# A change to a kernel

A Trainium2 kernel in raw Bass. Each change is traced through the code before it is run; then its result is given, and at the end why.

## The inputs

The reference program's inputs, by name, type and shape:

~~~text
x: float32 [8, 512, 512]
ctx_1024: float32 [8, 77, 512]
mask_BxS2_ik0: int32 [8, 77]
mask_BxS2_bk0: bool [8, 77]
L0_xattn_Wq: float32 [512, 512]
L0_xattn_bq: float32 [512]
L0_xattn_Wk: float32 [512, 512]
L0_xattn_bk: float32 [512]
L0_xattn_Wv: float32 [512, 512]
L0_xattn_bv: float32 [512]
L0_xattn_Wo: float32 [512, 512]
L0_xattn_bo: float32 [512]
L0_ffn_slot_init: float32 [64, 512]
L0_ffn_w1: float32 [1024, 256]
L0_ffn_b1: float32 [256]
L0_ffn_w2: float32 [256, 64]
L0_ffn_b2: float32 [64]
L0_ffn_tau: float32 [1]
L0_ffn_Wih: float32 [1536, 512]
L0_ffn_Whh: float32 [1536, 512]
L0_ffn_bih: float32 [1536]
L0_ffn_bhh: float32 [1536]
L0_ffn_wq: float32 [512, 128]
L0_ffn_bq: float32 [128]
L0_ffn_wk: float32 [512, 128]
L0_ffn_bk: float32 [128]
L0_ffn_wv: float32 [512, 512]
L0_ffn_bv: float32 [512]
L0_ffn_ln_g: float32 [512]
L0_ffn_ln_b: float32 [512]
L0_ffn_wvp: float32 [512, 512]
L0_ffn_bvp: float32 [512]
L0_ffn_wo: float32 [512, 512]
L0_ffn_bo: float32 [512]
L1_xattn_ln_x_g: float32 [512]
L1_xattn_ln_x_b: float32 [512]
L1_xattn_ln_l_g: float32 [512]
L1_xattn_ln_l_b: float32 [512]
L1_xattn_Wq: float32 [512, 1024]
L1_xattn_Wkv: float32 [512, 2048]
L1_xattn_Wout: float32 [1024, 512]
L1_xattn_ln_o_g: float32 [512]
L1_xattn_ln_o_b: float32 [512]
L1_ffn_Wg: float32 [8, 512]
L1_ffn_ln_scale: float32 [8, 512]
L1_ffn_ln_bias: float32 [8, 512]
L1_ffn_W1: float32 [8, 512, 128]
L1_ffn_b1: float32 [8, 128]
L1_ffn_W2: float32 [8, 128, 512]
L1_ffn_b2: float32 [8, 512]
~~~

## The kernel

This version passes the check below. Parts that the changes do not touch are left out, as marked.

~~~python
from contextlib import ExitStack
import numpy as np
import concourse.bass as bass
from concourse import mybir
F32 = mybir.dt.float32
F32R = mybir.dt.float32r
I32 = mybir.dt.int32
U32 = mybir.dt.uint32
ALU = mybir.AluOpType
ACT = mybir.ActivationFunctionType
AX = mybir.AxisListType.X
P = 128
EPS = 1e-5
# ... lines 14 to 16 left out
class Signal:
    def __init__(self, sem, orders):
        self.sem, self.known, self.order, self.same = sem, orders.get(sem.name), [], {}
        self.lead, self.reached = False, 0
        orders[sem.name] = self.order
    @property
    def per(self):
        return len(self.known) if self.known else 1
    def mark(self, *name):
        if name not in self.order and not self.lead:
            self.order.append(name)
        return self.sem, 1
    def start(self, engine):
        engine.sem_inc(self.sem, self.per)
    def due(self, engine, *name):
        if self.lead:
            self.lead_up(engine, *name)
    def lead_up(self, engine, *name):
        until = self.ordinal(name) - 1 if name else self.per
        if self.reached:
            engine.wait_ge(self.sem, self.reached)
        if until > self.reached:
            engine.sem_inc(self.sem, until - self.reached)
        self.reached = until + 1
# ... lines 41 to 46 left out
    def at(self, i, *name):
        return self.sem, i * self.per + (self.per + self.ordinal(name))
    def before(self, i, *name):
        return self.sem, i * self.per + self.ordinal(name)
class Stage:
    def __init__(self, nc, ctx, name, orders):
        self.nc, self.ctx, self.name, self.orders = nc, ctx, name, orders
    def sb(self, name, shape, dt=F32):
        return self.ctx.enter_context(self.nc.sbuf_tensor(f"{self.name}_{name}", shape, dt))
    def ps(self, name, shape):
        return self.ctx.enter_context(self.nc.psum_tensor(f"{self.name}_{name}", shape, F32))
    def sem(self, name):
        return self.ctx.enter_context(self.nc.semaphore(f"{self.name}_{name}"))
    def steps(self, name):
        return Signal(self.sem(name), self.orders)
def wait_apart(engine, step, passed):
    engine.wait_ge(*step)
    engine.sem_inc(passed, 1)
def f32(ap):
    return ap.bitcast(F32)
# ... lines 67 to 81 left out
    def on_sync(sp, first=0, end=len(weights)):
# ... lines 83 to 94 left out
    def cut(engine, n=len(weights)):
# ... lines 96 to 99 left out
        self.tiles, self.units = tiles, units
# ... lines 101 to 106 left out
        return self.units[max(m for m in range(len(self.units)) if m % r == n % r)], True
def take(engine, banks, read, i, unit):
    last, earlier = banks.user_before(unit)
    for signal in read:
        if signal.has("read", *last):
            engine.wait_ge(*(signal.before if earlier else signal.at)(i, "read", *last))
def build_layer0(nc, orders, a, x1_s, alphaT_s, si_s):
    B, T, D = a["x"].shape
    SK = a["ctx_1024"].shape[1]
    SKP = SK + SK % 2
    C, NT = D // P, T // P
# ... lines 118 to 121 left out
    NS = a["L0_ffn_slot_init"].shape[0]
# ... lines 123 to 125 left out
    with ExitStack() as ctx:
        st = Stage(nc, ctx, "l0", orders)
        sb, sem = st.sb, st.sem
        pair = lambda name, shape: (sb(name + "_hi", shape, F32R), sb(name + "_lo", shape, F32R))
        ident = sb("ident", [P, P])
        minus_half = sb("minus_half", [P, NT])
        ones = sb("ones", [P, P])
# ... lines 133 to 144 left out
        x1 = sb("x1", [P, NT, D])
        cx = sb("cx", [SK, D])
# ... lines 147 to 149 left out
        stats = sb("stats", [P, NT, 6])
        mv = sb("mv", [P, NT, 2])
        ve = sb("ve", [P, NT])
        rstd = sb("rstd", [P, NT])
        xn = sb("xn", [P, NT, D])
        xT = pair("xT", [P, C, T])
        cT = pair("cT", [P, C, SKP])
# ... lines 157 to 177 left out
        aT = sb("aT", [NS, T])
# ... lines 179 to 181 left out
        bank = [st.ps(f"bank{n}", [P, 512]) for n in range(8)]
        setup = sem("setup")
        passed = sem("passed")
        small = sem("small")
# ... lines 186 to 190 left out
        pe_s, act_s, dve_s, pool_s = (st.steps(n) for n in ("products", "act", "dve", "rstd"))
# ... lines 192 to 197 left out
        rows = lambda w: w.rearrange("(c p) n -> p c n", p=P)
# ... lines 199 to 205 left out
        smalls = [(slots0, a["L0_ffn_slot_init"]), (w1s, rows(a["L0_ffn_w1"][D:2 * D, :])),
# ... lines 207 to 212 left out
        units = [("xT", c) for c in range(C)]
# ... lines 214 to 225 left out
        banks = Banks(bank, units)
        block = ctx.enter_context(nc.Block())
        @block.sync
        def _(sp):
# ... lines 230 to 235 left out
            def load_context(i, last=None):
                one = lambda ap: ap[bass.ds(i, 1)]
# ... lines 238 to 243 left out
            def store(i):
                one = lambda ap: ap[bass.ds(i, 1)]
# ... lines 246 to 267 left out
        def _(pool):
# ... lines 269 to 278 left out
            def invert(i, ln):
                wait_apart(pool, dve_s.at(i, ln, "var"), passed)
                pool_s.due(pool, ln, "ve")
                pool.tensor_scalar(ve[:, :], mv[:, :, 1], EPS, None, ALU.add).then_inc(*pool_s.mark(ln, "ve"))
                pool.wait_ge(*pool_s.at(i, ln, "ve"))
                pool_s.due(pool, ln, "rstd")
                pool.tensor_tensor(rstd[:, :], ve[:, :], minus_half[:, :], ALU.pow).then_inc(*pool_s.mark(ln, "rstd"))
# ... lines 286 to 293 left out
        def _(pe):
# ... lines 295 to 313 left out
            def project(out, w, m0, m1, x, n0, n1, chunks=C):
                for k in range(chunks):
                    last = product(pe, out, (w[0][:, k, m0:m1], w[1][:, k, m0:m1]),
# ... lines 317 to 426 left out
        def _(act):
# ... lines 428 to 457 left out
            with act.Fori(0, B) as i:
                hi = lambda *args, **kw: hi_of(i, *args, **kw)
# ... lines 460 to 509 left out
        def _(dve):
# ... lines 511 to 581 left out
            with dve.Fori(0, B) as i:
                lo = lambda *args: lo_of(i, *args)
                def normalise(src, ln, step):
                    dve.wait_ge(*step)
                    for t in range(NT):
                        dve.tensor_scalar(xn[:, t, :], src[:, t, :], mv[:, t, 0:1], rstd[:, t:t + 1],
                                          ALU.subtract, ALU.mult).then_inc(*dve_s.mark(ln, "xn", t))
                dve.wait_ge(*pe_s.before(i, "si"))
                dve.wait_ge(*dve_s.before(i, "ln1", "var"))
# ... lines 591 to 602 left out
                def softmax_end(c):
# ... lines 604 to 609 left out
                    dve.tensor_tensor(E[:, :, hs, :], E[:, :, hs, :], rs[:, :, hs].unsqueeze(3).to_broadcast([P, NT, HC, SK]),
                                      ALU.mult).then_inc(*dve_s.mark("probs", c))
# ... lines 612 to 632 left out
                for t in range(NT):
                    dve.wait_ge(*pe_s.at(i, "Wo", t))
                    dve.tensor_tensor(x1[:, t, :], banks["Wo", t][:, :], x[:, t, :], ALU.add).then_inc(*dve_s.mark("read", "Wo", t))
                    dve.wait_ge(*dve_s.at(i, "read", "Wo", t))
                    dve.tensor_tensor(x1[:, t, :], x1[:, t, :], bo_bc[:, :], ALU.add).then_inc(*dve_s.mark("res", t))
# ... lines 638 to 644 left out
                dve.wait_ge(*dve_s.at(i, "ln2", "var"))
# ... lines 646 to 658 left out
                wait_apart(dve, dve_s.at(i, "read", "L"), passed)
                for t in range(NT):
                    dve.max(top[:, t, :], L[:, t, :]).then_inc(*dve_s.mark("top", t))
                wait_apart(dve, dve_s.at(i, "top", NT - 1), passed)
# ... lines 663 to 670 left out
                dve.tensor_tensor(el[:, :, :], el[:, :, :], rest[:, :, :], ALU.mult).then_inc(*dve_s.mark("kept"))
# ... lines 672 to 676 left out
                dve.wait_ge(*pe_s.before(i, "si"))
# ... lines 678 to 681 left out
                dve.wait_ge(*pe_s.at(i, "aT"))
                dve.wait_ge(aT_out, i * 16 + 16)
                dve.tensor_copy(aT[:, :], banks["aT",][0:NS, :]).then_inc(*dve_s.mark("aT"))
                dve.wait_ge(*pe_s.at(i, "si"))
                dve.tensor_scalar(den[:, :], banks["den",][0:NS, 0:1], 1e-8, None, ALU.add).then_inc(*dve_s.mark("read", "den"))
# ... lines 687 to 690 left out
                dve.tensor_scalar(si[:, :], banks["si",][0:NS, :], den[:, :], None, ALU.mult).then_inc(*dve_s.mark("si"))
def vdiag(tile, C, HC, p, hd, sk):
    return tile[0:sk, :, :].rearrange("k c (h w) -> k c h w", h=HC)[:, :, :, 0:hd]
def build_slots(nc, orders, a, si_s, vo_s):
    B = si_s.shape[0]
    NS, D = a["L0_ffn_slot_init"].shape
    DQ = a["L0_ffn_wq"].shape[1]
    C = D // P
    BS = B * NS
    NP = BS // P
    SCALE = float(DQ) ** -0.5
    with ExitStack() as ctx:
        st = Stage(nc, ctx, "sl", orders)
        sb, sem = st.sb, st.sem
        ident = sb("ident", [P, P])
        minus_half = sb("minus_half", [P, NP])
# ... lines 707 to 725 left out
        stats, mv = sb("stats", [P, NP, 6]), sb("mv", [P, NP, 2])
        rstd = sb("rstd", [P, NP])
        yT = siT
        svT = SnT
        vo = y
        bank = [st.ps(f"bank{n}", [P, 512]) for n in range(8)]
        setup, small, si_in, out = sem("setup"), sem("small"), sem("si_in"), sem("out")
        w_in = {n: sem(n + "_in") for n in ("WihT", "WhhT", "wqk", "wv", "wvp", "wo")}
        pe_s, act_s, dve_s, pool_s = (st.steps(n) for n in ("products", "act", "dve", "rstd"))
        rows = lambda w: w.rearrange("(c p) n -> p c n", p=P)
        units = [("siT", c) for c in range(C)] + [("gh", n) for n in range(3)]
# ... lines 737 to 741 left out
        banks = Banks(bank, units)
        dve_s.alias(("read", "q"), ("q",))
        dve_s.alias(("read", "k"), ("k",))
        for j in range(NP):
# ... lines 746 to 748 left out
            dve_s.alias(("read", "vo", j), ("vo", j))
# ... lines 750 to 760 left out
        smalls = [(S0T[:, :, :], rows(a["slot_init_T"])), (bih[:, :], a["L0_ffn_bih"]), (bhh[:, :], a["L0_ffn_bhh"]),
# ... lines 762 to 766 left out
        def _(sp):
            sp.dma_start(si[:, :, :], si_s.rearrange("(j b) s d -> (b s) j d", j=NP)).then_inc(si_in, 16)
            sp.dma_start(WhhT[:, :, :], rows(a["Whh_T"])).then_inc(w_in["WhhT"], 16)
            sp.dma_start(WihT[:, :, :], rows(a["Wih_T"])).then_inc(w_in["WihT"], 16)
            sp.dma_start(wq[:, :, :], rows(a["L0_ffn_wq"])).then_inc(w_in["wqk"], 16)
            sp.dma_start(wk[:, :, :], rows(a["L0_ffn_wk"])).then_inc(w_in["wqk"], 16)
            for n, t in (("wv", wv), ("wvp", wvp), ("wo", wo)):
                sp.dma_start(t[:, :, :], rows(a["L0_ffn_" + n])).then_inc(w_in[n], 16)
            for j in range(NP):
                sp.wait_ge(*dve_s.at(0, "vo", j))
                sp.dma_start(vo_s[2 * j:2 * j + 2].rearrange("b s d -> (b s) d"), vo[:, j, :]).then_inc(out, 16)
            sp.wait_ge(out, 16 * NP)
        @block.gpsimd
        def _(pool):
            pool.sem_inc(pool_s.sem, pool_s.per)
            make_identity(pool, ident, setup)
            pool.memset(minus_half[:, :], -0.5).then_inc(setup, 1)
            pool.memset(A[:, :, :], 0.0).then_inc(setup, 1)
            pool.wait_ge(*dve_s.at(0, "var"))
            pool.tensor_scalar(rstd[:, :], mv[:, :, 1], EPS, None, ALU.add).then_inc(*pool_s.mark("ve"))
            pool.wait_ge(*pool_s.at(0, "ve"))
            pool.tensor_tensor(rstd[:, :], rstd[:, :], minus_half[:, :], ALU.pow).then_inc(*pool_s.mark("rstd"))
        @block.tensor
        def _(pe):
            pe.sem_inc(pe_s.sem, pe_s.per)
            pe.wait_ge(setup, 4)
            pe.wait_ge(si_in, 16)
            def unit(*name):
                if banks.user_before(name)[1] is False:
                    take(pe, banks, (act_s, dve_s), 0, name)
                return banks[name]
            def matmuls(out, w, m0, m1, x, n0, n1):
                for k in range(C):
                    last = pe.matmul(out, w[:, k, m0:m1], x[:, k, n0:n1], start=(k == 0), stop=(k == C - 1))
                return last
            for c in range(C):
                ps = unit("siT", c)
                for j in range(NP):
                    m = pe.transpose(ps[:, j * P:(j + 1) * P], si[:, j, c * P:(c + 1) * P], ident[:, :])
                m.then_inc(*pe_s.mark("siT", c))
            pe.wait_ge(small, 16 * len(smalls))
            pe.wait_ge(w_in["WhhT"], 16)
            for n in range(3):
                ps = unit("gh", n)
                for c in range(C):
                    m = matmuls(ps[:, c * NS:(c + 1) * NS], WhhT, n * D + c * P, n * D + (c + 1) * P, S0T, 0, NS)
# ... lines 813 to 828 left out
            for j in range(NP):
# ... lines 830 to 835 left out
                pe.transpose(ps[:, 0:P], A[:, j, :], ident[:, :]).then_inc(*pe_s.mark("AT", j))
                ps = unit("y", j)
                pe.wait_ge(*dve_s.at(0, "AT", j))
                for c in range(C):
                    cols = slice(c * P, (c + 1) * P)
                    pe.matmul(ps[:, cols], AT[:, j, :], v[:, j, cols], start=True, stop=False)
                    m = pe.matmul(ps[:, cols], SnT[:, c, j * P:(j + 1) * P], ident[:, :], start=False, stop=True)
                m.then_inc(*pe_s.mark("y", j))
            for c in range(C):
                ps = unit("yT", c)
                for j in range(NP):
                    pe.wait_ge(*dve_s.at(0, "yn", j))
                    m = pe.transpose(ps[:, j * P:(j + 1) * P], y[:, j, c * P:(c + 1) * P], ident[:, :])
# ... lines 849 to 856 left out
            for j in range(NP):
                ps = unit("vo", j)
                matmuls(ps[:, :], svT, j * P, (j + 1) * P, wo, 0, D).then_inc(*pe_s.mark("vo", j))
        @block.scalar
        def _(act):
            act.sem_inc(act_s.sem, act_s.per)
            for dst, src in smalls:
                act.dma_start(dst, src).then_inc(small, 16)
            act.wait_ge(small, 16 * len(smalls))
# ... lines 866 to 874 left out
            for j in range(NP):
                act.wait_ge(*dve_s.at(0, "amx", j))
                for b in range(2):
                    s = slice(b * NS, (b + 1) * NS)
# ... lines 879 to 881 left out
        def _(dve):
            dve.sem_inc(dve_s.sem, dve_s.per)
            dve.wait_ge(setup, 4)
            dve.wait_ge(small, 16 * len(smalls))
            def copy(name, dst, *bias):
                dve.wait_ge(*pe_s.at(0, *name))
                if bias:
                    m = dve.tensor_scalar(dst, banks[name][:, :], bias[0], None, ALU.add)
# ... lines 890 to 894 left out
            dve.tensor_tensor(bhh[:, 0:2 * C], bhh[:, 0:2 * C], bih[:, 0:2 * C], ALU.add).then_inc(*dve_s.mark("b"))
            dve.wait_ge(*dve_s.at(0, "b"))
            for n in range(3):
                dve.wait_ge(*pe_s.at(0, "gh", n))
                for c in range(C):
                    g = n * C + c
                    dve.tensor_scalar(gh[:, g, :], banks["gh", n][:, c * NS:(c + 1) * NS], bhh[:, g:g + 1], None, ALU.add)\
                       .then_inc(*dve_s.mark("gh", n, c))
            dve.wait_ge(*dve_s.at(0, "gh", 2, C - 1))
            by_batch = lambda t: t.rearrange("p (b s) -> p b s", b=B)
            same = lambda t: t.unsqueeze(1).to_broadcast([P, B, NS])
            for c in range(C):
# ... lines 907 to 911 left out
                dve.tensor_tensor(r, gi[0], same(gh[:, c, :]), ALU.add).then_inc(*dve_s.mark("r in", c))
                dve.wait_ge(*pe_s.at(0, "gi", c, 1))
                dve.tensor_tensor(z, gi[1], same(gh[:, C + c, :]), ALU.add).then_inc(*dve_s.mark("z in", c))
                dve.wait_ge(*act_s.at(0, "r", c))
                dve.tensor_tensor(r, r, same(gh[:, 2 * C + c, :]), ALU.mult).then_inc(*dve_s.mark("r*h", c))
                dve.wait_ge(*dve_s.at(0, "r*h", c))
                dve.wait_ge(*pe_s.at(0, "gi", c, 2))
                dve.tensor_tensor(n, gi[2], r, ALU.add).then_inc(*dve_s.mark("n in", c))
# ... lines 920 to 922 left out
                dve.tensor_tensor(r, r, z, ALU.mult).then_inc(*dve_s.mark("z*", c))
                dve.wait_ge(*dve_s.at(0, "z*", c))
                dve.tensor_tensor(by_batch(SnT[:, c, :]), r, n, ALU.add).then_inc(*dve_s.mark("S", c))
            copy(("q",), qT[:, :], bq[:, 0:1])
            copy(("k",), kT[:, :], bk[:, 0:1])
            for j in range(NP):
                copy(("v", j), v[:, j, :])
            for j in range(NP):
                dve.wait_ge(*pe_s.at(0, "A", j))
                for b in range(2):
                    s = slice(b * NS, (b + 1) * NS)
                    m = dve.reduce_max(amx[s, j:j + 1], banks["A", j][s, s], AX)
                m.then_inc(*dve_s.mark("max", j))
                dve.wait_ge(*dve_s.at(0, "max", j))
                dve.tensor_scalar(amx[:, j:j + 1], amx[:, j:j + 1], -SCALE, None, ALU.mult).then_inc(*dve_s.mark("amx", j))
                dve.wait_ge(*act_s.at(0, "A", j, 1))
                dve.reciprocal(asum[:, j:j + 1], asum[:, j:j + 1]).then_inc(*dve_s.mark("rsum", j))
                dve.wait_ge(*dve_s.at(0, "rsum", j))
                dve.tensor_scalar(A[:, j, :], A[:, j, :], asum[:, j:j + 1], None, ALU.mult).then_inc(*dve_s.mark("A", j))
                copy(("AT", j), AT[:, j, :])
                dve.wait_ge(*pe_s.at(0, "y", j))
                dve.tensor_tensor(y[:, j, :], banks["y", j][:, :], bv_bc[:, :], ALU.add).then_inc(*dve_s.mark("y+bv", j))
                dve.wait_ge(*dve_s.at(0, "y+bv", j))
                dve.bn_stats(stats[:, j, :], y[:, j, :]).then_inc(*dve_s.mark("stats", j))
                dve.wait_ge(*dve_s.at(0, "stats", j))
                m = dve.bn_aggr(mv[:, j, :], stats[:, j, :])
            m.then_inc(*dve_s.mark("var"))
            dve.wait_ge(*dve_s.at(0, "var"))
            dve.wait_ge(*pool_s.at(0, "rstd"))
            for j in range(NP):
                dve.tensor_scalar(y[:, j, :], y[:, j, :], mv[:, j, 0:1], rstd[:, j:j + 1], ALU.subtract, ALU.mult)\
                   .then_inc(*dve_s.mark("normed", j))
                dve.wait_ge(*dve_s.at(0, "normed", j))
                dve.tensor_tensor(y[:, j, :], y[:, j, :], g_bc[:, :], ALU.mult).then_inc(*dve_s.mark("*g", j))
                dve.wait_ge(*dve_s.at(0, "*g", j))
                dve.tensor_tensor(y[:, j, :], y[:, j, :], b_bc[:, :], ALU.add).then_inc(*dve_s.mark("yn", j))
            for c in range(C):
                copy(("yT", c), yT[:, c, :])
            for c in range(C):
                copy(("sv", c), svT[:, c, :], bvp[:, c:c + 1])
            for j in range(NP):
                copy(("vo", j), vo[:, j, :])
def build_latents(nc, orders, a, x1_s, alphaT_s, vo_s, x2_s, z_s):
    B, T, D = x1_s.shape
    SK = a["ctx_1024"].shape[1]
    Z = z_s[0].shape[3]
    C, NT = D // P, T // P
    NS = vo_s.shape[1]
    NL = NT + 1
    with ExitStack() as ctx:
        st = Stage(nc, ctx, "la", orders)
        sb, sem = st.sb, st.sem
# ... lines 975 to 999 stand in the diff
                dve_s.alias(("read", "x2", m, t), ("x2", m, t))
# ... lines 1001 to 1082 stand in the diff
                                       scale=gain["l"][0][:, c:c + 1], bias=gain["l"][1][:, c:c + 1])\
                           .then_inc(*act_s.mark("full", m, c))
                    act.wait_ge(*pe_s.at(i, "cT", m))
                    for c in range(C):
# ... lines 1087 to 1133 stand in the diff
                           .then_inc(*dve_s.mark("lo", m, c))
class Claims:
    def __init__(self, name, orders):
        self.known, self.order = orders.get(name), []
        orders[name] = self.order
    def before(self, bank, unit):
        self.order.append((bank, unit))
        if not self.known:
            return unit, True
        n = len(self.order) - 1
        earlier = [u for b, u in self.known[:n] if b == bank]
        if earlier:
            return earlier[-1], False
        return [u for b, u in self.known if b == bank][-1], True
def build_perceiver(nc, orders, a, z_s, o_s):
    B = z_s[0].shape[0]
    C, Z = z_s[0].shape[2], z_s[0].shape[3]
    INNER = a["L1_xattn_Wq"].shape[1]
    SK = a["ctx_1024"].shape[1]
    T = a["x"].shape[1]
    SKP = Z - T
    NK = T + SK
    NT = T // P
    HD, H = 64, INNER // 64
    NPAIR = H // 2
    NC = NT + 1
    QH = 4
    SCALE = HD ** -0.5
    MASKED = 2.0 ** 126
    KEYS = [P] * NT + [SK]
    with ExitStack() as ctx:
        st = Stage(nc, ctx, "pa", orders)
        sb, sem = st.sb, st.sem
        two = lambda name, shape, dt=F32: [sb(f"{name}{n}", shape, dt) for n in range(2)]
        pair = lambda name, shape: (sb(name + "_hi", shape, F32R), sb(name + "_lo", shape, F32R))
        ident = sb("ident", [P, P])
        one_row = sb("one_row", [1, P])
        ones = sb("ones", [1, P], F32R)
        mask_words = sb("mask_words", [1, B * SK // 4], I32)
        mask_u = mask_words[:, :].bitcast(mybir.dt.uint8)
        mrow = sb("mrow", [1, B, SKP], F32R)
        z = pair("z", [P, C, Z])
        Wq = pair("Wq", [P, C, INNER])
        Wkv = pair("Wkv", [P, C, 2 * INNER])
        U = [two(f"U{m}", [P, T], F32R) for m in range(2)]
        Uc = two("Uc", [P, NPAIR, SKP], F32R)
        Qh = [two(f"Qh{m}", [P, T], F32R) for m in range(2)]
        Ql = [two(f"Ql{m}", [P, T], F32R) for m in range(2)]
        V = two("V", [P, NC, QH, P], F32R)
        Pr = two("Pr", [P, NT, NK + 1])
        RING = 4
        PTh, PTl = (sb(n, [P, RING, T], F32R) for n in ("PTh", "PTl"))
# ... lines 1186 to 1189 left out
        S = [st.ps(f"S{n}", [P, 1024]) for n in range(2)]
        bank = {n: st.ps(n, [P, 512]) for n in ("T0", "T1", "O", "J")}
        setup, mask_in, consts = sem("setup"), sem("mask_in"), sem("consts")
# ... lines 1193 to 1195 left out
        pe_s, act_s, dve_s = (st.steps(n) for n in ("products", "act", "dve"))
# ... lines 1197 to 1199 left out
        rows = lambda w: w.rearrange("(c p) n -> p c n", p=P)
        weights = []
        half = lambda w, n: w[:, :, n * 512:(n + 1) * 512]
        for name, tile, n in (("Wq", Wq, 0), ("Wkv", Wkv, 0), ("Wkv", Wkv, 1), ("Wkv", Wkv, 2), ("Wq", Wq, 1), ("Wkv", Wkv, 3)):
            weights.append((half(rows(a["L1_xattn_" + name]), n), half(tile[0], n), half(tile[1], n)))
# ... lines 1205 to 1213 left out
        lead = [("Q", 0), ("Kr", 0), ("Kc", 0), ("Kr", 1), ("Kc", 1), ("K", 0), ("V", 0, 0), ("V", 0, 2)]
# ... lines 1215 to 1220 left out
        begins.update(zip((60, 62, 63, 64, 65, 66, 68, 70), lead))
# ... lines 1222 to 1224 left out
        for n in range((H + 2) * NT + 1):
            h, t = divmod(n, NT)
            for kind, units in (("rsum", scored(n - 1)), ("norm", scored(n - 1)), ("least", scored(n))):
                dve_work += [(kind,) + u for u in units if kind != "norm" or u[1] not in ON_ACT]
# ... lines 1229 to 1258 left out
        def wait(engine, signal, i, earlier, *name):
            engine.wait_ge(*(signal.before if earlier else signal.at)(i, *name))
        block = ctx.enter_context(nc.Block())
        @block.sync
        def _(sp):
            sp.dma_start(mask_words[:, :], a["mask_BxS2_bk0"]).then_inc(mask_in, 16)
            w_sync(sp, 0, for_lead)
            def load(i):
                for n in range(2):
                    sp.dma_start(f32(z[n][:, :, :]), z_s[n][bass.ds(i, 1)].rearrange("b p c z -> p (b c) z")).then_inc(z_in, 16)
            def duplicate(i, p):
                m = p % 2
                sp.wait_ge(*act_s.at(i, "hi", "Q", p, 0))
                sp.dma_start(f32(Qh[m][0][HD:P, :]), f32(Qh[m][0][0:HD, :])).then_inc(dup[m], 16)
                sp.wait_ge(*act_s.at(i, "hi", "Q", p, 1))
                sp.dma_start(f32(Qh[m][1][0:HD, :]), f32(Qh[m][1][HD:P, :])).then_inc(dup[m], 16)
            def one_round(i, coming):
# ... lines 1276 to 1278 left out
                load(coming)
                duplicate(i, 0)
            load(0)
            w_sync(sp, for_lead, len(weights))
            duplicate(-1, 0)
            with sp.Fori(0, B - 1) as i:
                one_round(i, i + 1)
            one_round(B - 1, B - 1)
            sp.wait_ge(dup[0], 32 * (B * NPAIR // 2 + 1))
        @block.gpsimd
        def _(pool):
            make_identity(pool, ident, setup)
# ... lines 1291 to 1297 left out
        def _(pe):
# ... lines 1299 to 1301 left out
            def claim(i, u, b):
                last, earlier = claims.before(b, u)
                for s in (act_s, dve_s):
                    if s.has("read", *last):
                        wait(pe, s, i, earlier, "read", *last)
                return bank[b] if b in bank else S[int(b[1])]
            def project(u, part):
                ps, kind = bank[bank_of(u)], u[0]
                if kind == "Kr":
                    for k in part:
                        last = product(pe, ps[0:SK, :], [x[:, k, T:T + SK] for x in z],
                                       [w[:, k, u[1] * T:(u[1] + 1) * T] for w in Wkv], k == 0, k == C - 1)
                elif kind == "Kc":
                    for n in range(NPAIR // 2):
                        last = pe.transpose(ps[:, n * SKP:n * SKP + SK], low_or_keys[:, n * P:(n + 1) * P], ident[0:SK, 0:SK])
                elif kind in ("Q", "K"):
                    for k in part:
                        last = product(pe, ps[:, :], [w[:, k, u[1] * P:(u[1] + 1) * P] for w in (Wq if kind == "Q" else Wkv)],
                                       [x[:, k, 0:T] for x in z], k == 0, k == C - 1)
                else:
# ... lines 1322 to 1324 left out
                    for k in range(C):
                        last = product(pe, out, [x[:, k, j * P:j * P + KEYS[j]] for x in z],
                                       [w[:, k, n0:n0 + QH * HD] for w in Wkv], k == 0, k == C - 1)
                if part == parts(u)[-1]:
                    last.then_inc(*pe_s.mark(*u))
            pe_s.lead = True
            pe.wait_ge(z_in, 32)
            for n, u in enumerate(lead):
                if n:
                    pe.wait_ge(*(act_s if u[0] == "Kc" else dve_s).at(-1, "read", *lead[n - 1]))
                pe_s.lead_up(pe, *u)
                for part in parts(u):
                    project(u, part)
            pe_s.lead_up(pe)
            pe_s.lead = False
            w_cut(pe)
            with pe.Fori(0, B) as i:
                for u in work:
                    kind = u[0]
                    if kind == "X":
                        _, unit, part = u
                        if part == parts(unit)[0]:
                            if unit == lead[0]:
# ... lines 1348 to 1350 left out
                    elif kind == "S":
                        _, h, t = u
                        p, x = h // 2, h % 2
                        if t == 0 and x == 0:
# ... lines 1355 to 1357 left out
                            else:
                                pe.wait_ge(*dve_s.before(i, "read", "K", 0))
                        ps = claim(i, u, "S%d" % (t % 2))
                        cols = slice(t * P, (t + 1) * P)
# ... lines 1362 to 1392 left out
        def _(act):
            act.sem_inc(o_out, 16)
# ... lines 1395 to 1432 left out
            with act.Fori(0, B) as i:
                def store(p):
                    act.wait_ge(*dve_s.at(i, "O", 2 * p + 1))
                    act.dma_start(o_s[bass.ds(i, 1), p].rearrange("b p t -> (b p) t"), O[:, :]).then_inc(o_out, 16)
# ... lines 1437 to 1462 left out
            act.wait_ge(o_out, 16 * (B * NPAIR + 1))
        @block.vector
        def _(dve):
            dve.wait_ge(setup, 10)
            dve.tensor_copy(ones[:, :], one_row[:, :]).then_inc(consts, 1)
            dve.wait_ge(mask_in, 16)
            dve.tensor_scalar(mrow[:, :, 0:SK], mask_u.rearrange("o (b s) -> o b s", b=B), 1.0, -MASKED,
                              ALU.subtract, ALU.mult).then_inc(consts, 1)
# ... lines 1471 to 1473 left out
            def read(i, u):
# ... lines 1475 to 1477 left out
                if kind == "V":
                    dve.wait_ge(*act_s.at(i, "hi", *u))
# ... lines 1480 to 1484 left out
                for x in range(2):
                    r, o = slice(x * HD, (x + 1) * HD), slice((1 - x) * HD, (2 - x) * HD)
                    name = ("read", *u) if x else ("lo", *u)
                    dve.wait_ge(*act_s.at(i, "hi", *u, x))
# ... lines 1489 to 1494 left out
                    elif kind == "Q":
                        dve.scalar_tensor_tensor(Ql[u[1] % 2][x][r, :], ps[r, :], -SCALE, f32(Qh[u[1] % 2][x][r, :]),
                                                 ALU.mult, ALU.subtract).then_inc(*dve_s.mark(*name))
# ... lines 1498 to 1506 left out
            with dve.Fori(0, B) as i:
                def normalise(h, t):
                    dve.wait_ge(*dve_s.at(i, "rsum", h, t))
                    p = Pr[h % 2][:, t, 0:NK]
                    dve.tensor_scalar(p, p, rs[:, h % 2, t:t + 1], None, ALU.mult).then_inc(*dve_s.mark("probs", h, t))
# ... lines 1512 to 1539 left out
def build_experts(nc, orders, a, o_s, x2_s, out):
    B, T, D = a["x"].shape
    C, NT = D // P, T // P
    K = a["L1_xattn_Wout"].shape[0] // P
    E, _, HE = a["L1_ffn_W1"].shape
    GROUPS = (range(0, NT // 2), range(NT // 2, NT))
    with ExitStack() as ctx:
        st = Stage(nc, ctx, "ex", orders)
        sb, sem = st.sb, st.sem
        pair = lambda name, shape: (sb(name + "_hi", shape, F32R), sb(name + "_lo", shape, F32R))
        ident = sb("ident", [P, P])
        eight = sb("eight", [P, E])
        minus_half = sb("minus_half", [P, NT])
# ... lines 1553 to 1567 left out
        stats, mv = sb("stats", [P, NT, 6]), sb("mv", [P, NT, 2])
        ve, rstd = sb("ve", [P, NT]), sb("rstd", [P, NT])
# ... lines 1570 to 1583 left out
        bank = {n: st.ps(n, [P, 512]) for n in "ABCD"}
        setup, small, w1_in, b2_in = sem("setup"), sem("small"), sem("w1_in"), sem("b2_in")
        passed = sem("passed")
# ... lines 1587 to 1589 left out
        pe_s, act_s, dve_s, pool_s = (st.steps(n) for n in ("products", "act", "dve", "pool"))
# ... lines 1591 to 1595 left out
        rows = lambda w: w.rearrange("(c p) n -> p c n", p=P)
# ... lines 1597 to 1610 left out
        smalls = [(gain[:, :], a["L1_ffn_ln_scale"]), (shift[:, :], a["L1_ffn_ln_bias"]), (b1[:, :], a["L1_ffn_b1"]),
# ... lines 1612 to 1614 left out
        one = lambda ap, i: ap[bass.ds(i, 1)].rearrange("b (t p) d -> p (b t) d", p=P)
# ... lines 1616 to 1661 left out
                        pool.tensor_scalar(ve[:, s], mv[:, s, 1], scale, eps, ALU.mult, ALU.add).then_inc(*pool_s.mark(ln, "ve", n))
                        pool.wait_ge(*pool_s.at(i, ln, "ve", n))
                        pool.tensor_tensor(rstd[:, s], ve[:, s], minus_half[:, s], ALU.pow).then_inc(*pool_s.mark(ln, "rstd", n))
        @block.tensor
        def _(pe):
# ... lines 1667 to 1678 left out
            with pe.Fori(0, B) as i:
                def claim(ps, b, *u):
                    last, earlier = claims.before(b, u)
# ... lines 1682 to 1870 left out
                dve.tensor_copy(LT[:, :], bank["C"][0:E, :]).then_inc(*dve_s.mark("read", "LT"))
                dve.wait_ge(*pe_s.at(i, "L"))
                dve.tensor_copy(L[:, :, :], bank["D"][:, 0:NT * E].rearrange("p (t e) -> p t e", e=E)).then_inc(*dve_s.mark("read", "L"))
# ... lines 1874 to 1885 left out
                dve.tensor_copy(hotT[:, :], bank["D"][0:E, :]).then_inc(*dve_s.mark("hotT"))
# ... lines 1887 to 1914 left out
def two_layers(nc, orders, a, out):
    B, T, D = a["x"].shape
    SK = a["ctx_1024"].shape[1]
    NS = a["L0_ffn_slot_init"].shape[0]
    INNER = a["L1_xattn_Wq"].shape[1]
    Z = T + SK + SK % 2
    def scratch(name, *shape):
        return nc.dram_tensor(name, shape, F32, kind="Internal").ap()
    x1_s, x2_s = scratch("x1_s", B, T, D), scratch("x2_s", B, T, D)
    alphaT_s = scratch("alphaT_s", B, NS, T)
    si_s, vo_s = scratch("si_s", B, NS, D), scratch("vo_s", B, NS, D)
    z_s = [scratch(f"z{n}_s", B, P, D // P, Z) for n in range(2)]
# ... lines 1927 to 1953 left out
    orders = {}
# ... lines 1955 to 1957 left out
~~~

## The check

Each version is built for the chip and then run in the instruction-level simulator with its race detector on. The run must end, and the outputs must be finite and agree with the reference within bounds. A version can fail by a data race, a semaphore race, a deadlock, NaN or inf, wrong values, a read of memory that it has not written, or a refusal by the build. The simulator fills memory that was never written with NaN and refuses most reads of bytes that still belong to an earlier tile.

## Change 1, to the kernel above

~~~diff
--- before.py
+++ after.py
@@ -975,25 +975,23 @@
         two = lambda name, shape, dt=F32: [sb(f"{name}{n}", shape, dt) for n in range(2)]
         ident = sb("ident", [P, P])
         minus_half = sb("minus_half", [P, NL])
-        ones = sb("ones", [1, P])
-        bo = sb("bo", [1, D])
         gain = {n: (sb(n + "g", [P, C]), sb(n + "b", [P, C])) for n in ("x", "l")}
         x1, x2 = two("x1", [P, NT, D]), two("x2", [P, NT, D])
-        aT, vo, cx = two("aT", [NS, T]), two("vo", [NS, D]), two("cx", [SK, D])
+        aT, vo, cx = two("aT", [NS + 1, T]), two("vo", [NS + 1, D]), two("cx", [SK, D])
         stats, mv = two("stats", [P, NL, 6]), two("mv", [P, NL, 2])
         ve, rstd = two("ve", [P, NL]), two("rstd", [P, NL])
         xn, cn = two("xn", [P, NT, D]), two("cn", [SK, D])
         full = two("full", [P, C, Z])
         z_hi, z_lo = two("z_hi", [P, C, Z], F32R), two("z_lo", [P, C, Z], F32R)
         bank = [st.ps(f"bank{n}", [P, 512]) for n in range(8)]
-        setup, small = sem("setup"), sem("small")
+        setup, small, ones_row = sem("setup"), sem("small"), sem("ones_row")
         passed = sem("passed")
         ins = [{n: sem(f"{n}_in{m}") for n in ("x1", "aT", "vo", "cx")} for m in range(2)]
         x2_out, z_out = [sem(f"x2_out{m}") for m in range(2)], [sem(f"z_out{m}") for m in range(2)]
         pe_s, act_s, dve_s, pool_s = (st.steps(n) for n in ("products", "act", "dve", "rstd"))
         units = []
         for m in range(2):
-            units += [("x2", m, t) for t in range(NT)] + [("zT", m, c) for c in range(C)] + [("cT", m)]
+            units += [("x2", 1 - m, t) for t in range(NT)] + [("zT", m, c) for c in range(C)] + [("cT", m)]
         banks = Banks(bank, units)
         for m in range(2):
             for t in range(NT):
@@ -1001,82 +999,109 @@
             for c in range(C):
                 act_s.alias(("read", "zT", m, c), ("full", m, c))
             act_s.alias(("read", "cT", m), ("full", m, C, C - 1))
-        smalls = [(bo[:, :], a["L0_ffn_bo"].rearrange("(o n) -> o n", o=1))]
+        bo = a["L0_ffn_bo"].rearrange("(o n) -> o n", o=1)
+        smalls = [(vo[m][NS:NS + 1, :], bo) for m in range(2)]
         for n in gain:
             smalls += [(gain[n][0][:, :], a[f"L1_xattn_ln_{n}_g"]), (gain[n][1][:, :], a[f"L1_xattn_ln_{n}_b"])]
         PAIRS = B // 2
+        SETUP = 7
+        def earlier(signal, i, m, *name):
+            return signal.at(i, *name) if m else signal.before(i, *name)
+        def arrived(i, m, load):
+            return ins[m][load], i * 16 + (16 if m else 32)
         block = ctx.enter_context(nc.Block())
         @block.sync
         def _(sp):
+            def load(b, m, used=None):
+                one = lambda ap: ap[bass.ds(b, 1)]
+                if used is not None:
+                    sp.wait_ge(*earlier(dve_s, used, m, "x2", m, NT - 1))
+                sp.dma_start(x1[m][:, :, :], one(x1_s).rearrange("b (t p) d -> p (b t) d", p=P)).then_inc(ins[m]["x1"], 16)
+                sp.dma_start(aT[m][0:NS, :], one(alphaT_s).rearrange("b s t -> (b s) t")).then_inc(ins[m]["aT"], 16)
+                sp.dma_start(vo[m][0:NS, :], one(vo_s).rearrange("b s d -> (b s) d")).then_inc(ins[m]["vo"], 16)
+                if used is not None:
+                    sp.wait_ge(*dve_s.at(used, "cn", m))
+                sp.dma_start(cx[m][:, :], one(a["ctx_1024"]).rearrange("b s d -> (b s) d")).then_inc(ins[m]["cx"], 16)
+            load(0, 0)
             for dst, src in smalls:
                 sp.dma_start(dst, src).then_inc(small, 16)
-            with sp.Fori(0, PAIRS) as i:
+            load(1, 1)
+            with sp.Fori(0, PAIRS - 1) as i:
                 for m in range(2):
-                    one = lambda ap: ap[bass.ds(2 * i + m, 1)]
-                    sp.wait_ge(*dve_s.before(i, "x2", m, NT - 1))
-                    sp.dma_start(x1[m][:, :, :], one(x1_s).rearrange("b (t p) d -> p (b t) d", p=P)).then_inc(ins[m]["x1"], 16)
-                    sp.dma_start(aT[m][:, :], one(alphaT_s).rearrange("b s t -> (b s) t")).then_inc(ins[m]["aT"], 16)
-                    sp.dma_start(vo[m][:, :], one(vo_s).rearrange("b s d -> (b s) d")).then_inc(ins[m]["vo"], 16)
-                    sp.wait_ge(*dve_s.before(i, "cn", m))
-                    sp.dma_start(cx[m][:, :], one(a["ctx_1024"]).rearrange("b s d -> (b s) d")).then_inc(ins[m]["cx"], 16)
+                    load(2 * i + m + 2, m, i)
+            load(B - 2, 0, PAIRS - 1)
         @block.gpsimd
         def _(pool):
-            pool.sem_inc(pool_s.sem, pool_s.per)
             make_identity(pool, ident, setup)
             pool.memset(minus_half[:, :], -0.5).then_inc(setup, 1)
-            pool.memset(ones[:, :], 1.0).then_inc(setup, 1)
             for m in range(2):
                 pool.memset(mv[m][:, :, :], 1.0).then_inc(setup, 1)
+            for m in range(2):
                 pool.memset(full[m][:, :, :], 0.0).then_inc(setup, 1)
+            def invert(i, m):
+                wait_apart(pool, dve_s.at(i, "var", m), passed)
+                pool_s.due(pool, "ve", m)
+                pool.tensor_scalar(ve[m][:, 0:NT], mv[m][:, 0:NT, 1], 1.0 + EPS, EPS * EPS, ALU.mult, ALU.add)\
+                    .then_inc(*pool_s.mark("ve", m))
+                pool_s.due(pool, "vc", m)
+                pool.tensor_scalar(ve[m][:, NT:NL], mv[m][:, NT:NL, 1], EPS, None, ALU.add).then_inc(*pool_s.mark("vc", m))
+                pool.wait_ge(*pool_s.at(i, "vc", m))
+                pool_s.due(pool, "rstd", m)
+                pool.tensor_tensor(rstd[m][:, :], ve[m][:, :], minus_half[:, :], ALU.pow).then_inc(*pool_s.mark("rstd", m))
+            pool_s.lead = True
+            invert(-1, 0)
+            pool_s.lead_up(pool)
+            pool_s.lead = False
             with pool.Fori(0, PAIRS) as i:
                 for m in range(2):
-                    wait_apart(pool, dve_s.at(i, "var", m), passed)
-                    pool.tensor_scalar(ve[m][:, 0:NT], mv[m][:, 0:NT, 1], 1.0 + EPS, EPS * EPS, ALU.mult, ALU.add)\
-                        .then_inc(*pool_s.mark("ve", m))
-                    pool.tensor_scalar(ve[m][:, NT:NL], mv[m][:, NT:NL, 1], EPS, None, ALU.add).then_inc(*pool_s.mark("vc", m))
-                    pool.wait_ge(*pool_s.at(i, "vc", m))
-                    pool.tensor_tensor(rstd[m][:, :], ve[m][:, :], minus_half[:, :], ALU.pow).then_inc(*pool_s.mark("rstd", m))
+                    invert(i, 1 - m)
         @block.tensor
         def _(pe):
-            pe.sem_inc(pe_s.sem, pe_s.per)
-            pe.wait_ge(setup, 8)
+            def read_out(i, m):
+                pe.wait_ge(*arrived(i, m, "aT"))
+                pe.wait_ge(*arrived(i, m, "vo"))
+                for t in range(NT):
+                    if not pe_s.lead:
+                        take(pe, banks, (act_s, dve_s), i, ("x2", m, t))
+                    pe_s.due(pe, "x2", m, t)
+                    pe.matmul(banks["x2", m, t][:, :], aT[m][:, t * P:(t + 1) * P], vo[m][:, :], start=True, stop=True)\
+                      .then_inc(*pe_s.mark("x2", m, t))
+            pe.wait_ge(setup, SETUP)
+            pe.wait_ge(ones_row, 2)
             pe.wait_ge(small, 16 * len(smalls))
+            pe_s.lead = True
+            read_out(-1, 0)
+            pe_s.lead_up(pe)
+            pe_s.lead = False
             with pe.Fori(0, PAIRS) as i:
-                def unit(*name):
-                    take(pe, banks, (act_s, dve_s), i, name)
-                    return banks[name]
                 for m in range(2):
-                    pe.wait_ge(ins[m]["aT"], i * 16 + 16)
-                    pe.wait_ge(ins[m]["vo"], i * 16 + 16)
-                    for t in range(NT):
-                        ps = unit("x2", m, t)
-                        pe.matmul(ps[:, :], ones[:, :], bo[:, :], start=True, stop=False)
-                        pe.matmul(ps[:, :], aT[m][:, t * P:(t + 1) * P], vo[m][:, :], start=False, stop=True)\
-                          .then_inc(*pe_s.mark("x2", m, t))
+                    read_out(i, 1 - m)
                     for c in range(C):
-                        ps = unit("zT", m, c)
+                        take(pe, banks, (act_s, dve_s), i, ("zT", m, c))
                         for t in range(NT):
                             if c == 0:
                                 pe.wait_ge(*dve_s.at(i, "xn", m, t))
-                            tr = pe.transpose(ps[:, t * P:(t + 1) * P], xn[m][:, t, c * P:(c + 1) * P], ident[:, :])
+                            tr = pe.transpose(banks["zT", m, c][:, t * P:(t + 1) * P], xn[m][:, t, c * P:(c + 1) * P], ident[:, :])
                         tr.then_inc(*pe_s.mark("zT", m, c))
-                    ps = unit("cT", m)
+                    take(pe, banks, (act_s, dve_s), i, ("cT", m))
                     pe.wait_ge(*dve_s.at(i, "cn", m))
                     for c in range(C):
-                        tr = pe.transpose(ps[:, c * SK:(c + 1) * SK], cn[m][:, c * P:(c + 1) * P], ident[0:SK, 0:SK])
+                        tr = pe.transpose(banks["cT", m][:, c * SK:(c + 1) * SK], cn[m][:, c * P:(c + 1) * P], ident[0:SK, 0:SK])
                     tr.then_inc(*pe_s.mark("cT", m))
         @block.scalar
         def _(act):
-            act.sem_inc(act_s.sem, act_s.per)
+            act_s.start(act)
             for m in range(2):
                 act.sem_inc(x2_out[m], 16)
                 act.sem_inc(z_out[m], 32)
             act.wait_ge(small, 16 * len(smalls))
-            act.wait_ge(setup, 8)
+            act.wait_ge(setup, SETUP)
             with act.Fori(0, PAIRS) as i:
                 for m in range(2):
+                    one = lambda ap: ap[bass.ds(2 * i + m, 1)]
+                    act.wait_ge(*earlier(dve_s, i, m, "x2", m, NT - 1))
+                    act.dma_start(one(x2_s).rearrange("b (t p) d -> p (b t) d", p=P), x2[m][:, :, :]).then_inc(x2_out[m], 16)
                     act.wait_ge(*dve_s.before(i, "lo", m, C - 1))
-                    act.wait_ge(z_out[m], i * 32 + 32)
                     for c in range(C):
                         act.wait_ge(*pe_s.at(i, "zT", m, c))
                         act.activation(full[m][:, c, 0:T], banks["zT", m, c][:, :], ACT.Identity,
@@ -1087,47 +1112,59 @@
                         act.activation(full[m][:, c, T:T + SK], banks["cT", m][:, c * SK:(c + 1) * SK], ACT.Identity,
                                        scale=gain["x"][0][:, c:c + 1], bias=gain["x"][1][:, c:c + 1])\
                            .then_inc(*act_s.mark("full", m, C, c))
+                    act.wait_ge(z_out[m], i * 32 + 32)
                     for c in range(C):
-                        act.wait_ge(*act_s.at(i, "full", m, C, C - 1))
+                        act.wait_ge(*act_s.at(i, "full", m, C, c))
                         act.activation(z_hi[m][:, c, :], full[m][:, c, :], ACT.Copy).then_inc(*act_s.mark("hi", m, c))
-                    act.wait_ge(*dve_s.at(i, "x2", m, NT - 1))
-                    act.dma_start(x2_s[bass.ds(2 * i + m, 1)].rearrange("b (t p) d -> p (b t) d", p=P), x2[m][:, :, :])\
-                       .then_inc(x2_out[m], 16)
+                    act.wait_ge(*act_s.at(i, "hi", m, C - 1))
+                    act.dma_start(one(z_s[0]).rearrange("b p c z -> p (b c) z"), f32(z_hi[m][:, :, :])).then_inc(z_out[m], 16)
                     act.wait_ge(*dve_s.at(i, "lo", m, C - 1))
-                    act.dma_start(z_s[0][bass.ds(2 * i + m, 1)].rearrange("b p c z -> p (b c) z"), f32(z_hi[m][:, :, :])).then_inc(z_out[m], 16)
-                    act.dma_start(z_s[1][bass.ds(2 * i + m, 1)].rearrange("b p c z -> p (b c) z"), f32(z_lo[m][:, :, :])).then_inc(z_out[m], 16)
+                    act.dma_start(one(z_s[1]).rearrange("b p c z -> p (b c) z"), f32(z_lo[m][:, :, :])).then_inc(z_out[m], 16)
             for m in range(2):
                 act.wait_ge(x2_out[m], 16 * (PAIRS + 1))
                 act.wait_ge(z_out[m], 32 * (PAIRS + 1))
         @block.vector
         def _(dve):
-            dve.sem_inc(dve_s.sem, dve_s.per)
-            dve.wait_ge(setup, 8)
+            for m in range(2):
+                dve.memset(aT[m][NS:NS + 1, :], 1.0).then_inc(ones_row, 1)
+            dve.wait_ge(setup, SETUP)
+            def add_and_measure(i, m):
+                dve.wait_ge(*arrived(i, m, "x1"))
+                if not dve_s.lead:
+                    dve.wait_ge(x2_out[m], i * 16 + (16 if m else 32))
+                dve.wait_ge(*arrived(i, m, "cx"))
+                dve_s.due(dve, "stats", m, NT)
+                dve.bn_stats(stats[m][0:SK, NT, :], cx[m][:, :]).then_inc(*dve_s.mark("stats", m, NT))
+                for t in range(NT):
+                    dve.wait_ge(*pe_s.at(i, "x2", m, t))
+                    dve_s.due(dve, "x2", m, t)
+                    dve.tensor_tensor(x2[m][:, t, :], banks["x2", m, t][:, :], x1[m][:, t, :], ALU.add)\
+                       .then_inc(*dve_s.mark("x2", m, t))
+                for t in range(NT):
+                    dve.wait_ge(*dve_s.at(i, "x2", m, t))
+                    dve_s.due(dve, "stats", m, t)
+                    dve.bn_stats(stats[m][:, t, :], x2[m][:, t, :]).then_inc(*dve_s.mark("stats", m, t))
+                wait_apart(dve, dve_s.at(i, "stats", m, NT - 1), passed)
+                dve_s.due(dve, "var", m)
+                for t in range(NL):
+                    rows = slice(0, SK if t == NT else P)
+                    last = dve.bn_aggr(mv[m][rows, t, :], stats[m][rows, t, :])
+                last.then_inc(*dve_s.mark("var", m))
+            dve_s.lead = True
+            add_and_measure(-1, 0)
+            dve_s.lead_up(dve)
+            dve_s.lead = False
             with dve.Fori(0, PAIRS) as i:
                 for m in range(2):
-                    dve.wait_ge(ins[m]["x1"], i * 16 + 16)
-                    dve.wait_ge(x2_out[m], i * 16 + 16)
-                    for t in range(NT):
-                        dve.wait_ge(*pe_s.at(i, "x2", m, t))
-                        dve.tensor_tensor(x2[m][:, t, :], banks["x2", m, t][:, :], x1[m][:, t, :], ALU.add)\
-                           .then_inc(*dve_s.mark("x2", m, t))
-                        dve.wait_ge(*dve_s.at(i, "x2", m, t))
-                        dve.bn_stats(stats[m][:, t, :], x2[m][:, t, :]).then_inc(*dve_s.mark("stats", m, t))
-                    dve.wait_ge(ins[m]["cx"], i * 16 + 16)
-                    dve.bn_stats(stats[m][0:SK, NT, :], cx[m][:, :]).then_inc(*dve_s.mark("stats", m, NT))
-                    wait_apart(dve, dve_s.at(i, "stats", m, NT), passed)
-                    for t in range(NL):
-                        rows = slice(0, SK if t == NT else P)
-                        last = dve.bn_aggr(mv[m][rows, t, :], stats[m][rows, t, :])
-                    last.then_inc(*dve_s.mark("var", m))
-                    dve.wait_ge(*dve_s.at(i, "var", m))
-                    dve.wait_ge(*pool_s.at(i, "rstd", m))
+                    dve.wait_ge(*earlier(dve_s, i, m, "var", m))
+                    dve.wait_ge(*earlier(pool_s, i, m, "rstd", m))
                     dve.wait_ge(*pe_s.before(i, "cT", m))
                     for t in range(NT):
                         dve.tensor_scalar(xn[m][:, t, :], x2[m][:, t, :], mv[m][:, t, 0:1], rstd[m][:, t:t + 1],
                                           ALU.subtract, ALU.mult).then_inc(*dve_s.mark("xn", m, t))
                     dve.tensor_scalar(cn[m][:, :], cx[m][:, :], mv[m][0:SK, NT, 0:1], rstd[m][0:SK, NT:NL],
                                       ALU.subtract, ALU.mult).then_inc(*dve_s.mark("cn", m))
+                    add_and_measure(i, 1 - m)
                     for c in range(C):
                         dve.wait_ge(*act_s.at(i, "hi", m, c))
                         dve.tensor_tensor(z_lo[m][:, c, :], full[m][:, c, :], f32(z_hi[m][:, c, :]), ALU.subtract)\
~~~

### Trace

**1. The diff, in order.**
- Tiles: `ones` and `bo` go. `aT`, `vo` grow to `[NS + 1, ...]`, with row NS holding 1.0 and the bias. A semaphore `ones_row` is added.
- `units`: `("x2", m, t)` becomes `("x2", 1 - m, t)`, which reshuffles the PSUM banks.
- `smalls`: the bias goes into `vo[m][NS]` twice. `SETUP = 7`, `earlier` and `arrived` are new.
- SP: `load(0, 0)`, the smalls, `load(1, 1)`, a loop of PAIRS - 1, then a spare `load(B - 2, 0, PAIRS - 1)`.
- Pool: `invert`, with a lead call at i = -1.
- PE: `read_out(-1, 0)` as a lead, then `read_out(i, 1 - m)`. One matmul replaces two.
- ACT: the x2 store moves first, the z_out wait moves before `hi`, and the z_hi store goes out earlier.
- DVE: memsets of the ones row, `add_and_measure` with a lead, then pipelining by one batch.

**2. Setup count and the extra row.** Does 7 match? The old 8 counted minus_half, ones, two mv and two full, six in all, so `make_identity` gives 2. `build_slots` agrees, with 4 = 2 + 2. The new count is 2 + 1 + 4 = 7. The slot code pairs two batches in 128 partitions, so NS = 64: the memset starts at partition 64 and the matmul contracts 65 rows. Row 64 of `aT` is written by DVE before `ones_row` reaches 2; row 64 of `vo` is written by smalls. PE waits for `ones_row` 2 and `16 * len(smalls)`. Later loads write only `0:NS`, so both rows survive. 1.0 times bo gives the old sum.

**3. Loads.** `arrived(-1, 0)` asks 16 and `arrived(0, 0)` asks 32; `arrived(0, 1)` asks 16. Buffer 0 gets 1 + (PAIRS - 1) + 1 loads for PAIRS + 1 uses, and buffer 1 gets PAIRS for PAIRS. In trip 0, `load(2, 0, 0)` waits `before(0, "x2", 0, NT - 1)`, the lead's x2. That x2 waited for PE's last product, so x1, aT and vo are free. The cx load waits `at(0, "cn", 0)`, the last reader of cx[0]. In a middle trip i the same lines refer to batch 2i. In the last trip batch B - 2 is read again and only its discarded x2 is made. The first load's count was consumed before the next load of the same buffer, so there is no mixed fill of a DMA semaphore. These counts hold.

**4. x2, mv and z buffers.** Could `add_and_measure(0, 0)` overwrite x2[0] before its store? It waits `x2_out[0]` >= 32: 16 from the start, 16 from ACT's trip-0 store. Buffer 1 asks 16i + 16, the store of trip i - 1. xn's reads of x2[0] precede through lo, hi, zT. mv is rewritten after DVE has waited for pool's rstd. For z, ACT waits `z_out` 32i + 32 before `hi`, and DVE's lo waits on `hi`, so the z_lo DMA is also covered. `hi` waits `("full", m, C, c)`, which follows all of `full[m][:, c]`. These accesses are ordered.

**5. Lead semaphores.** `lead_up` raises each signal to one below the due ordinal, and the instruction supplies the next increment. `at(-1, name)` equals the ordinal. DVE's lead marks stats, x2, stats and var of m = 0 in loop order. `wait_apart` on stats NT - 1 also covers stats NT, marked earlier. After the lead each signal stands at `per`, as trip 0's `before(0, ...)` expects. No cycle appears: PE's lead needs only loads, DVE's lead needs PE, and pool's lead needs DVE's var.

**6. PSUM banks.** `banks["zT", m, c][:, :]`, 512 wide, goes to `0:T`, so T = 512 and NT = 4; x2's 512-wide bank against D gives C = 4. The 18 units number:
- 0-3: x2(1, t)
- 4-7: zT(0, c)
- 8: cT(0)
- 9-12: x2(0, t)
- 13-16: zT(1, c)
- 17: cT(1)

The printed `m % r == n % r` line of the bank class, over eight tiles, puts n in bank n mod 8. Bank 1 therefore serves 1 = x2(1, 1), 9 = x2(0, 0) and 17 = cT(1). Bank 2 serves x2(1, 2) and x2(0, 1); bank 3 serves x2(1, 3) and x2(0, 2); bank 4 serves zT(0, 0) and x2(0, 3).

**7. Does every lead product survive until DVE reads it?** The lead `read_out(-1, 0)` writes units 9 to 12, banks 1 to 4, without `take`. Trip 0 then calls `read_out(0, 1)`.
- x2(1, 0), bank 0: the last user is zT(1, 3), earlier trip. Nothing in the lead used bank 0, so this is harmless.
- x2(1, 1), bank 1: `take` finds the highest unit congruent to 1, which is cT(1), with `earlier` True. The wait is `act_s.before(0, "read", "cT", 1)`, the ordinal of `("full", 1, C, C - 1)`, at most `per`. `act_s.start(act)` added `per` before any work, so the wait passes at once.
- x2(1, 2), bank 2: the last user is x2(0, 1), waited on `dve_s.before(0, ...)`, which is the lead's DVE read. Covered.
- x2(1, 3) is covered likewise, and so is zT(0, 0) in bank 4.

So x2(1, 1) overwrites bank 1, which holds the lead's x2(0, 0), with no wait for DVE's `tensor_tensor(x2[0][:, 0, :], banks["x2", 0, 0]...)`.

**8. Does some other wait close it?** Between the lead and that matmul PE passes `pe_s.lead_up(pe)`, which waits only on PE's own semaphore; `arrived(0, 1, "aT")` and `"vo"`, whose load SP issues without any DVE wait; and x2(1, 0)'s satisfied wait. The dve wait for x2(0, 1) comes only at the next matmul, after the damage. DVE meanwhile needs x1, cx, a bn_stats and PE's x2(0, 0) before it reads. In a middle trip cT(1) of trip i - 1 was itself written after a `take` on x2(0, 0), so the wait on cT(1) implies that read; at i = 0 the cT(1) link never ran. The Trainium skill's PSUM page requires engines on one bank and quadrant to be kept apart by semaphores, and says the hardware does not arbitrate.

**9. Weighing.** Loads, stores, the ones row and the lead counts close. The PSUM access stays open: PE's x2(1, 1) against DVE's read of x2(0, 0), both in bank 1 on entry to the loop, with no ordering path on any schedule. The detector should report that before any value comparison, although wrong values would be the consequence if the overwrite came first. The forecast is a data race.

Verdict before the run: it fails with a data race (chance of passing: 5 in 100).

### Result

The version failed with a data race.

~~~text
PsumBankConflict: PSUM bank conflict (core 0): PE WRITE(la_bank1) and the earlier DVE READ(la_bank1) both use PSUM bank 1, partitions 0-31, and nothing orders them: the earlier instruction is DVE instruction #1275 and engine PE is only synchronized with DVE instructions through #1273.
Prior Instruction I-2961 : DVE TensorTensor wait:S[la_dve]>=25 out=[dt.float32@la_x20_set:[[2048, 128], [1, 512]]] in=[dt.float32@la_bank1_set:[[512, 128], [1, 512]], dt.float32@la_x10_set:[[2048, 128], [1, 512]]] op=AluOpType.add  update:S[la_dve]++1
Current Instruction I-2657 :  PE Matmult wait:S[la_act]>=R[PE_tmp_2654] out=[dt.float32@la_bank1_set:[[512, 128], [1, 512]]] in=[dt.float32@la_vo1_set:[[512, 65], [1, 512]], dt.float32@la_aT1_set+128:[[512, 65], [1, 128]]] start_tensor_calc=True stop_tensor_calc=True tile_size=(128, 128) tile_position=(0, 0)  update:S[la_products]++1
~~~

## Trying a fix

Step 7 found this: DVE #1275, I-2961, is the lead's add of `x2`(0, 0), reading `la_bank1`; PE's I-2657 is trip 0's `x2`(1, 1), whose `la_act` wait passes at once. PE needs the lead's DVE read before entering its loop.

~~~diff
--- before.py
+++ after.py
@@ -1072,4 +1072,5 @@
             pe_s.lead = True
             read_out(-1, 0)
+            pe.wait_ge(*dve_s.at(-1, "x2", 0, 0))
             pe_s.lead_up(pe)
             pe_s.lead = False
~~~

The wait asks `la_dve` for 26, which the lead's add supplies, so PE cannot enter trip 0 before bank 1 is read. Banks 2 to 4 keep their `take` waits. DVE needs only loads, setup and PE's product issued before the wait, so no cycle arises; later increments follow the counted one. Later trips stay ordered through cT(1). The remaining risk is a second fault that this one hid. Chance of passing: 88 in 100.

The patched version passed the check.

The run confirms that the added wait orders the lead's read before PE's trip 0; the patched version was not run on a chip. It cures the fault and keeps the pipelining. It holds slightly more than the pair needs: `x2(1, 0)`, in bank 0, now waits too and loses that overlap with the lead's add. A wait on `dve_s.before(i, "x2", 0, 0)` just before the `x2(1, 1)` product would spare it.

## Why change 1 failed

A wait on a bank's previous-trip user whose semaphore was pre-credited before any work protects only if that user ran or the bank was empty. This follows from `take`, and from `act_s.start(act)`, which credits a trip that never ran. Before the change no product preceded the loop, so the credit stood for empty banks.

A chip would be exposed too. The Trainium skill's PSUM page says hardware does not arbitrate bank and quadrant collisions, and that colliding reads mostly return wrong data; an early matmul would also replace the unread product. A chip was not run.

The trace in hindsight. The forecast was right. Steps 7 and 8 decided it: they found the wait that proves nothing at i = 0, found no other wait that closes the gap, and showed why later trips are safe. Step 6 rested on a partly left-out bank class (the value of r is not printed). The message settles it for the pair at fault: both products are in `la_bank1`. It also confirms the 65 contracted rows of step 2. The patched version supports the ordering found in steps 3 to 5, whose lines it leaves unchanged, in the simulator only. Two side remarks there say too little, without effect on the verdict. In step 3 the spare pass of the last trip makes not only the discarded x2 but also its stats, `mv`, `ve` and `rstd`, which reach no output. In step 5 PE's lead needs `setup` and `ones_row` as well as loads, and neither of them depends on PE.

To carry over. When a loop is software-pipelined with a lead-in that skips the bank claim, list which bank each lead product occupies and check that the next write to that bank is ordered after that product's read, by a wait before the loop or in its first trip. A wait on a previous-trip user that never ran, and whose semaphore was pre-credited before any work, does not give that order.
